# How the expert loop's Pool program waits for a finished tile before sending it to the output

A Trainium2 kernel in raw Bass, reviewed for correctness before it was run.

## The reference

~~~python
import numpy as np
import jax
import jax.numpy as jnp
def _softmax(x, axis=-1):
    return jax.nn.softmax(x, axis=axis)
def _gelu(x):
    return jax.nn.gelu(x, approximate=True)
def _silu(x):
    return jax.nn.silu(x)
def _sigmoid(x):
    return jax.nn.sigmoid(x)
def _layernorm(x, axis=-1, eps=1e-05):
    m = jnp.mean(x, axis=axis, keepdims=True)
    v = jnp.var(x, axis=axis, keepdims=True)
    return (x - m) / jnp.sqrt(v + eps)
def _scatter_add(tgt, idx, src, axis=0):
    return tgt.at[idx].add(src)
def _segment_sum(src, seg, n):
    return jax.ops.segment_sum(src, seg, n)
kernel_name = 'mk_flamingo_gated_d1_seqx_r2_066b34'
def setup_inputs(seed: int=0):
    np.random.seed(seed)
    _w = jnp.asarray
    def _rec_inputs():
        import jax
        import jax.numpy as jnp
        _rk = jax.random.key(seed)
        x = -0.0002928 + 1 * jax.random.normal(jax.random.fold_in(_rk, 1), (8, 512, 512), jnp.float32)
        _lenS = 512 - jax.random.randint(jax.random.fold_in(_rk, 7), (8,), 0, max(1, 512 // 4) + 1, jnp.int32)
        _lenS2 = 512 - jax.random.randint(jax.random.fold_in(_rk, 8), (8,), 0, max(1, 512 // 4) + 1, jnp.int32)
        _ctx_1024P = jax.random.normal(jax.random.fold_in(_rk, 11), (8, 16, 512), jnp.float32)
        _ctx_1024c = jax.random.dirichlet(jax.random.fold_in(_rk, 511), 0.3 * jnp.ones((16,), jnp.float32), (8, 512))
        _ctx_1024t = jnp.einsum('bsk,bkd->bsd', _ctx_1024c, _ctx_1024P)
        _ctx_1024t = _ctx_1024t * jax.lax.rsqrt(jnp.mean(jnp.square(_ctx_1024t)) + 1e-12) * 0.953939
        ctx_1024 = -1.39393e-06 + 0.999914 * (_ctx_1024t + 0.3 * jax.random.normal(jax.random.fold_in(_rk, 611), (8, 512, 512), jnp.float32))
        _g = jax.random.normal(jax.random.fold_in(_rk, 9001), (2, 1), jnp.float32)
        _g = jnp.sign(_g) * jnp.maximum(jnp.abs(_g), 1.0) + (_g == 0) * 1.0
        g_xattn = _g[0]
        g_ffn = _g[1]
        return (x, ctx_1024, g_xattn, g_ffn)
    x, ctx_1024, g_xattn, g_ffn = _rec_inputs()
    def _L0_xattn_setup():
        import jax, jax.numpy as jnp
        import numpy as np
        EMB = 512
        HEADS = 16
        HEAD_DIM = EMB // HEADS
        key = jax.random.key(seed)
        ks = jax.random.split(key, 11)
        B, S = (2, 1024)
        scale = 1.0 / np.sqrt(EMB)
        inp = {'query': jax.random.normal(ks[0], (B, S, EMB), jnp.float32), 'key': jax.random.normal(ks[1], (B, S, EMB), jnp.float32), 'value': jax.random.normal(ks[2], (B, S, EMB), jnp.float32), 'Wq': jax.random.normal(ks[3], (EMB, EMB), jnp.float32) * scale, 'bq': jnp.zeros((EMB,), jnp.float32), 'Wk': jax.random.normal(ks[4], (EMB, EMB), jnp.float32) * scale, 'bk': jnp.zeros((EMB,), jnp.float32), 'Wv': jax.random.normal(ks[5], (EMB, EMB), jnp.float32) * scale, 'bv': jnp.zeros((EMB,), jnp.float32), 'Wo': jax.random.normal(ks[6], (EMB, EMB), jnp.float32) * scale, 'bo': jnp.zeros((EMB,), jnp.float32)}
        return inp
    _L0_xattn_all = _L0_xattn_setup()
    _L0_xattn_in = {k: v for k, v in _L0_xattn_all.items() if k in ('Wq', 'bq', 'Wk', 'bk', 'Wv', 'bv', 'Wo', 'bo')}
    del _L0_xattn_all
    def _L0_ffn_setup():
        import jax, jax.numpy as jnp
        import numpy as np
        B, S, H, E = (4, 1024, 512, 8)
        key = jax.random.key(seed)
        k1, k2, k3 = jax.random.split(key, 3)
        scale_w = 1.0 / np.sqrt(H)
        return {'x': jax.random.normal(k1, (B, S, H), dtype=jnp.float32), 'router_w': jax.random.normal(k2, (H, E), dtype=jnp.float32) * scale_w, 'router_b': jnp.zeros((E,), dtype=jnp.float32), 'expert_w': jax.random.normal(k3, (E, H, H), dtype=jnp.float32) * scale_w, 'expert_b': jnp.zeros((E, H), dtype=jnp.float32)}
    _L0_ffn_all = _L0_ffn_setup()
    _L0_ffn_in = {k: v for k, v in _L0_ffn_all.items() if k in ('router_w', 'router_b', 'expert_w', 'expert_b')}
    del _L0_ffn_all
    return {'x': x, 'ctx_1024': ctx_1024, 'g_xattn': g_xattn, 'g_ffn': g_ffn, 'L0_xattn_Wq': _L0_xattn_in['Wq'], 'L0_xattn_bq': _L0_xattn_in['bq'], 'L0_xattn_Wk': _L0_xattn_in['Wk'], 'L0_xattn_bk': _L0_xattn_in['bk'], 'L0_xattn_Wv': _L0_xattn_in['Wv'], 'L0_xattn_bv': _L0_xattn_in['bv'], 'L0_xattn_Wo': _L0_xattn_in['Wo'], 'L0_xattn_bo': _L0_xattn_in['bo'], 'L0_ffn_router_w': _L0_ffn_in['router_w'], 'L0_ffn_router_b': _L0_ffn_in['router_b'], 'L0_ffn_expert_w': _L0_ffn_in['expert_w'], 'L0_ffn_expert_b': _L0_ffn_in['expert_b']}
def reference(x, ctx_1024, g_xattn, g_ffn, L0_xattn_Wq, L0_xattn_bq, L0_xattn_Wk, L0_xattn_bk, L0_xattn_Wv, L0_xattn_bv, L0_xattn_Wo, L0_xattn_bo, L0_ffn_router_w, L0_ffn_router_b, L0_ffn_expert_w, L0_ffn_expert_b):
    import jax
    import jax.numpy as jnp
    def _L0_xattn_ref(query, key, value, Wq, bq, Wk, bk, Wv, bv, Wo, bo):
        import jax, jax.numpy as jnp
        import numpy as np
        EMB = 512
        HEADS = 16
        HEAD_DIM = EMB // HEADS
        B, S, _ = query.shape
        Q = query @ Wq.T + bq
        K = key @ Wk.T + bk
        V = value @ Wv.T + bv
        Q = Q.reshape(B, S, HEADS, HEAD_DIM).transpose(0, 2, 1, 3)
        K = K.reshape(B, S, HEADS, HEAD_DIM).transpose(0, 2, 1, 3)
        V = V.reshape(B, S, HEADS, HEAD_DIM).transpose(0, 2, 1, 3)
        scores = jnp.einsum('bhqd,bhkd->bhqk', Q, K) / jnp.sqrt(jnp.asarray(HEAD_DIM, Q.dtype))
        attn = jax.nn.softmax(scores, axis=-1)
        ctx = jnp.einsum('bhqk,bhkd->bhqd', attn, V)
        ctx = ctx.transpose(0, 2, 1, 3).reshape(B, S, EMB)
        return ctx @ Wo.T + bo
    def _L0_ffn_ref(x, router_w, router_b, expert_w, expert_b):
        import jax, jax.numpy as jnp
        import numpy as np
        B, S, H, E = (4, 1024, 512, 8)
        b, s, h = x.shape
        xt = x.reshape(b * s, h)
        logits = xt @ router_w + router_b
        probs = jax.nn.softmax(logits, axis=-1)
        gate = jnp.max(probs, axis=-1)
        idx = jnp.argmax(probs, axis=-1)
        out_all = jnp.einsum('th,ehd->ted', xt, expert_w) + expert_b[None, :, :]
        e_out = jnp.take_along_axis(out_all, idx[:, None, None], axis=1)[:, 0, :]
        y = gate[:, None] * e_out
        return y.reshape(b, s, h)
    x = x + jnp.tanh(g_xattn[0]) * _L0_xattn_ref(_layernorm(x, axis=-1), ctx_1024, ctx_1024, L0_xattn_Wq, L0_xattn_bq, L0_xattn_Wk, L0_xattn_bk, L0_xattn_Wv, L0_xattn_bv, L0_xattn_Wo, L0_xattn_bo)
    x = x + jnp.tanh(g_ffn[0]) * _L0_ffn_ref(_layernorm(x, axis=-1), L0_ffn_router_w, L0_ffn_router_b, L0_ffn_expert_w, L0_ffn_expert_b)
    return x
_drawn_inputs = setup_inputs
def setup_inputs(seed=0):
    import zlib
    import numpy as np
    out = dict(_drawn_inputs(seed))
    spreads = {'L0_xattn_bq': (0.0, 0.1),
     'L0_xattn_bk': (0.0, 0.1),
     'L0_xattn_bv': (0.0, 0.1),
     'L0_xattn_bo': (0.0, 0.1),
     'L0_ffn_router_b': (0.0, 0.1),
     'L0_ffn_expert_b': (0.0, 0.1)}
    factors = {}
    for name, (base, spread) in spreads.items():
        noise = np.random.default_rng([zlib.crc32(name.encode()), seed]).standard_normal(out[name].shape)
        drawn = base * np.exp(spread * noise) if base else spread * noise
        out[name] = jnp.asarray(drawn.astype(out[name].dtype))
    for name, factor in factors.items():
        out[name] = (out[name] * factor).astype(out[name].dtype)
    return out
~~~

## The kernel before

This version passed the check below.

Parts that the change does not touch are left out, as marked.

~~~python
from contextlib import ExitStack
import concourse.bass as bass
from concourse import mybir
F32 = mybir.dt.float32
F32R = mybir.dt.float32r
BF16 = mybir.dt.bfloat16
I32 = mybir.dt.int32
U32 = mybir.dt.uint32
ALU = mybir.AluOpType
ACT = mybir.ActivationFunctionType
AX = mybir.AxisListType
B, S, D = 8, 512, 512
HEADS, HD = 16, 32
E = 8
P = 128
NT = S // P
NF = D // P
HG = P // HD
TOKENS = B * S
SCALE = 1.0 / float(HD) ** 0.5
EPS = 1e-5
ROW = D + 3
MAXROW = 3 * HD
TILES = 40
STEPS = [
# ... lines 26 to 30 left out
THROUGH_JB = {"V", "SUM", "SC", "NM", "NMP", "Q", "K", "OP", "T", "RT", "RL", "RS", "RC", "MT"}
LOADS = ["R0", "R1", "C0", "C1", "C2", "R2", "C3", "R3", "X0", "X1", "X2", "X3"]
CONSUMER = {"R": ("OP", 0), "C": ("T", 0), "X": ("T", NT)}
NSLOT = 3
SLOTS = 4
# ... lines 36 to 46 left out
def load_count(name):
    same = [x for x in LOADS if x[0] == name[0] and slot_of(x) == slot_of(name)]
    return len(same), same.index(name)
def wait(eng, sem, per, b, offset, alone=None):
    if isinstance(b, int):
        if per * b + offset > 0:
            eng.wait_ge(sem, per * b + offset)
    else:
        assert per + offset > 0
        value = b * per + offset
        if alone is not None:
            value = eng.snap(value)
            eng.wait_ge(alone, 1)
        eng.wait_ge(sem, value)
def tenant_before(name, first, last):
    loads = [m for m in LOADS if not (first and m[0] == "R") and not (last and m[0] != "R")]
# ... lines 63 to 66 left out
def build(nc, x, ctx, g_xattn, g_ffn, wq, bq, wk, bk, wv, bv, wo, bo, rw, rb, ew, eb, out):
    rows_dram = nc.dram_tensor("rows", [TOKENS, ROW], F32, kind="Internal").ap()
    lists_dram = nc.dram_tensor("lists", [E * TOKENS, 1], F32, kind="Internal").ap()
    out_rows = out.rearrange("b s d -> (b s) d")
    with ExitStack() as keep:
        def kept(name, shape, dt=F32):
            return keep.enter_context(nc.sbuf_tensor(name, shape, dt))
# ... lines 74 to 78 left out
def attention_part(nc, keep, x, ctx, g_xattn, g_ffn, wq, bq, wk, bk, wv, bv, wo, bo, rw, rb, rows_dram, lists_dram,
                   counts, ident, ew):
    with ExitStack() as es:
        attention_only = ExitStack()
        def kept(name, shape, dt=F32):
            return keep.enter_context(nc.sbuf_tensor(name, shape, dt))
        def sb(name, shape, dt=F32):
            return attention_only.enter_context(nc.sbuf_tensor(name, shape, dt))
        def ps(name, shape):
            return es.enter_context(nc.psum_tensor(name, shape, F32))
        def sem(name):
            return es.enter_context(nc.semaphore(name))
# ... lines 91 to 149 left out
        nat = [probs[:, 0], probs[:, 1], psum_keys[:, :, :], values[:, :, :]]
        def wait_staged(eng, name, b):
            n, k = load_count(name)
            wait(eng, staged[name], 16 * n, b, 16 * (k + 1))
        def late(kind, u4):
            return u4 - 1 if kind == "NM" else u4 - 2
        def target(c):
            return (0, c + 2) if c < 2 else (1, c - 2)
        def skipped(kind, c, first, last):
# ... lines 159 to 165 left out
            return False
        def steps(b, first=False, last=False):
            for c in range(4):
                before_c = sum(split(item)[0] in THROUGH_JB for step in STEPS[:c] for item in step)
                for kind, n, j in with_banks(STEPS[c]):
                    if not skipped(kind, c, first, last):
                        yield c, kind, n, None if j is None else (j + before_c) % 2
        def all_batches(eng, body):
            body(0, first=True)
            with eng.Fori(1, B - 1) as b:
                body(b)
            body(B - 1, last=True)
        OPENING = "T0 T1 T2 LX0 T3 LX1 T4 LX2 T5 LX3 T6 T7 Q K".split()
        OPENING_2 = ["MT", "Q", "K"]
        CLOSING = ["OU", "SUM", "SC", "NM"]
        EPILOGUE = ("OP0 LR0 OP1 RT0 LR1 RL0 W0 RS0 RT1 RC0 RL1 W1 RS1 OP2 RC1 LR2 W2 OP3 RT2 LR3 RL2 W3 RS2 RT3 RC2 "
                    "RL3 W4 RS3 W5 RC3 W6 W7").split()
        def sync_program(sp, attention):
            def load(name, b):
# ... lines 185 to 188 left out
                sp.dma_start(stage[slot_of(name)][:], rows_of).then_inc(staged[name], 16)
            def load_after(kind, n, b, first=False, last=False):
                for name in LOADS:
                    before, there = tenant_before(name, first, last)
                    if there and before and (CONSUMER[before[0]][0], CONSUMER[before[0]][1] + int(before[1])) == (kind, n):
# ... lines 194 to 197 left out
                        load(name, b)
            def first_loads(b, first=False, last=False):
                wait(sp, s["t_mm"], 8, b, 8 if not isinstance(b, int) or b < B else 0, s["began"])
                for name in LOADS:
# ... lines 202 to 243 left out
            for i, v in enumerate((bq, bk, bv)):
                sp.dma_start(bias[:, i, :], v.rearrange("(c p) -> p c", p=P), allow_slow_non_contiguous=True).then_inc(s["c_in0"], 16)
            sp.dma_start(g_all[:, 0:1], g_xattn.partition_broadcast(P)).then_inc(s["c_in0"], 16)
            sp.dma_start(g_all[:, 1:2], g_ffn.partition_broadcast(P)).then_inc(s["c_in0"], 16)
# ... lines 248 to 256 left out
            stack(1, 0, 0)
            def body(b, first=False, last=False):
                first_loads(b, first, last)
                for c, kind, n, j in steps(b, first, last):
# ... lines 261 to 268 left out
        def tensor_program(pe, attention):
# ... lines 270 to 277 left out
            def jb_free(j):
                if free[j] is not None:
                    wait(pe, *free[j])
            def jb_held(j, sem_, per, b, offset):
                free[j] = (sem_, per, b, offset)
            def item(kind, n, c, b, db=0, j=None):
                u4 = 4 * db + c
                if kind == "A":
                    if n < NT:
                        if n == 0:
                            wait(pe, s["max_rows_in"], 128, b, 32 * (u4 + 1))
                        for h2 in range(2):
                            wait(pe, s["exp_done"], 32, b, 8 * u4 + 2 * n + h2 - 1)
                            for h in (2 * h2, 2 * h2 + 1):
                                last = nc.tensor.matmul(
                                    sc[:, h, :], k_stack[c % 2][0:MAXROW + 2, h * S + n * P:h * S + (n + 1) * P],
                                    q_stack[c % 2][0:MAXROW + 2, h * S:(h + 1) * S], start=True, stop=True)
                            last.then_inc(s["st_done"], 1)
                    if n >= 1:
# ... lines 297 to 307 left out
                elif kind == "M":
# ... lines 309 to 313 left out
                    nc.tensor.matmul(mb[:], q_stack[st][0:MAXROW, n * P:(n + 1) * P],
                                     k_stack[st][0:MAXROW, h * S:(h + 1) * S], start=True, stop=True)\
                        .then_inc(s["ms_done"], 1)
                elif kind == "MT":
# ... lines 318 to 321 left out
                elif kind == "SUM":
                    wait(pe, s["acc_done"], 24, b, 6 * (u4 - 1) + 6)
                    jb_free(j)
                    for h in range(HG):
                        last = nc.tensor.matmul(jbs[j][h * HD:(h + 1) * HD, :], ones[:], psum_keys[:, h, :],
                                                start=True, stop=True)
                    last.then_inc(s["sum_mm"], 1)
                    jb_held(j, s["sum_used"], 4, b, u4)
# ... lines 330 to 383 left out
                elif kind == "RL":
                    wait(pe, s["rt_done"], NT, b, -NT + n + 1)
                    jb_free(j)
                    for k in range(NF):
                        last = nc.tensor.matmul(jbs[j][k * HD:(k + 1) * HD, 0:P], rw_pad[:, k, :], x2_t[:, k, :],
                                                start=True, stop=True)
                    last.then_inc(s["rl_mm"], 1)
                    jb_held(j, s["rl_done"], NT, b, -NT + n + 1)
                elif kind == "RS":
                    wait(pe, s["rl_done"], NT, b, -NT + n + 1)
                    jb_free(j)
                    nc.tensor.matmul(jbs[j][:, 0:E], part[:], sel[:], start=True, stop=True).then_inc(s["rs_mm"], 1)
                    jb_held(j, s["rs_done"], NT, b, -NT + n + 1)
                elif kind == "RC":
                    wait(pe, s["oh_done"], NT, b, -NT + n + 1)
                    jb_free(j)
                    nc.tensor.matmul(jbs[j][:, 0:E], before[:], chosen[:], start=True, stop=True)
                    nc.tensor.matmul(jbs[j][:, E:2 * E], ones_b[:], chosen[:], start=True, stop=True).then_inc(s["rc_mm"], 1)
                    jb_held(j, s["rc_done"], NT, b, -NT + n + 1)
            def wait_staged_pe(name, b, db):
# ... lines 404 to 426 left out
            for kind, n, j in with_banks(OPENING_2):
                item(kind, n, 1 if kind != "MT" else -1, 0, 0, j)
            def body(b, first=False, last=False):
                mt_bank = [j for c, kind, n, j in steps(0) if kind == "MT"][-1]
                if not first:
# ... lines 432 to 445 left out
        def scalar_program(act, attention):
# ... lines 447 to 532 left out
            for kind, n, j in with_banks(OPENING_2):
                item(kind, n, 1 if kind != "MT" else -1, 0, 0, j)
            def body(b, first=False, last=False):
                for c, kind, n, j in steps(b, first, last):
                    if kind in ("Q", "K"):
# ... lines 538 to 546 left out
        def vector_program(dve, attention):
            def chain(sem_, per, b, offset):
                k = [0]
                def link(ins, alone=None):
                    k[0] += 1
                    assert k[0] <= per[1]
                    ins.then_inc(sem_, 1)
                    wait(dve, sem_, per[0] * per[1], b, offset * per[1] + k[0], alone)
                return link
            def layernorm_stats(link, src, st):
                nc.vector.bn_stats(st[:, 0:6], src)
                nc.vector.drain()
                link(nc.vector.bn_aggr(st[:, 6:8], st[:, 0:6]))
                link(nc.vector.tensor_scalar(st[:, 11:12], st[:, 6:7], -1.0, None, ALU.mult))
                return nc.vector.tensor_scalar(st[:, 8:9], st[:, 7:8], EPS, None, ALU.add)
            def item(kind, n, c, b, db=0, j=None):
                u4 = 4 * db + c
# ... lines 564 to 580 left out
                elif kind in ("NM", "NMP"):
# ... lines 582 to 586 left out
                    nc.vector.scalar_tensor_tensor(heads_lo[:, g % 4, :], heads_raw[:], bias[:, 2, g % 4:g % 4 + 1],
                                                   heads_hi[:, g % 4, :].bitcast(F32), ALU.add, ALU.subtract)\
                        .then_inc(s["nm_done"], 1)
                elif kind == "W":
# ... lines 591 to 593 left out
                elif kind in ("Q", "K"):
                    i = 0 if kind == "Q" else 1
                    wait(dve, s["hi_done"], 8, b, 2 * u4 + i + 1)
                    nc.vector.scalar_tensor_tensor(qk_lo[:, i, :], jbs[j][:], bias[:, i, c:c + 1],
                                                   qk_hi[:, i, :].bitcast(F32), ALU.add, ALU.subtract)\
                        .then_inc(s["lo_done"], 1)
                elif kind == "LX":
# ... lines 601 to 610 left out
                elif kind == "OP":
# ... lines 612 to 615 left out
                    nc.vector.scalar_tensor_tensor(row[n % 2][:, 0:D], jbs[j][:], tanh_g[:, 0:1], stage[slot_of(name)][:],
                                                   ALU.mult, ALU.add).then_inc(s["x1_done"], 1)
                elif kind == "LR":
                    link = chain(s["lr_chain"], (NT, 2), b, n - NT)
# ... lines 620 to 625 left out
                elif kind == "RS":
                    link = chain(s["rs_chain"], (NT, 8), b, n - NT)
                    wait(dve, s["rs_mm"], NT, b, -NT + n + 1)
                    link(nc.vector.tensor_tensor(rt[:, 0:8], jbs[j][:, 0:E], rb_all[:], ALU.add))
                    link(nc.vector.tensor_reduce(rt[:, 16:17], rt[:, 0:8], AX.X, ALU.max))
                    nc.vector.tensor_scalar(rt[:, 17:18], rt[:, 16:17], -1.0, None, ALU.mult).then_inc(s["rs_done"], 1)
                    link(nc.vector.tensor_scalar(rt[:, 24:32], rt[:, 0:8], rt[:, 16:17], float(-E), ALU.is_equal, ALU.mult))
                    link(nc.vector.tensor_tensor(rt[:, 32:40], rt[:, 24:32], numbers[:], ALU.add))
                    link(nc.vector.tensor_reduce(rt[:, 20:21], rt[:, 32:40], AX.X, ALU.min))
                    link(nc.vector.tensor_scalar(rt[:, 40:48], rt[:, 32:40], rt[:, 20:21], None, ALU.is_equal))
# ... lines 636 to 639 left out
                elif kind == "RC":
                    link = chain(s["rc_chain"], (NT, 6), b, n - NT)
                    wait(dve, s["rc_mm"], NT, b, -NT + n + 1)
                    link(nc.vector.tensor_tensor(rt[:, 48:56], jbs[j][:, 0:E], counts[:], ALU.add))
                    link(nc.vector.tensor_tensor(rt[:, 56:64], rt[:, 48:56], rt[:, 40:48], ALU.mult))
                    link(nc.vector.tensor_tensor(counts[:], jbs[j][:, E:2 * E], counts[:], ALU.add))
                    link(nc.vector.reduce_sum(rt[:, 64:65], rt[:, 56:64], axis=AX.X))
                    wait(dve, s[f"listed{n % 2}"], 32, b, -32 + 16 * (n // 2) + 16)
                    link(nc.vector.tensor_copy(token_of[n % 2][:], token[:]))
                    link(nc.vector.tensor_scalar(token[:], token[:], float(P), None, ALU.add))
                    nc.vector.tensor_copy(dest[n % 2][:], rt[:, 64:65]).then_inc(s["rc_done"], 1)
            if not attention:
# ... lines 652 to 676 left out
            for kind, n, j in with_banks(OPENING_2):
                item(kind, n, 1 if kind != "MT" else -1, 0, 0, j)
            def body(b, first=False, last=False):
                for c, kind, n, j in steps(b, first, last):
                    if kind in ("Q", "K"):
# ... lines 682 to 688 left out
            for kind, n, j in with_banks(CLOSING):
                item(kind, n, 0, B, 0, j)
        def gpsimd_program(pool, attention):
            def item(kind, n, c, b, db=0, j=None):
                u4 = 4 * db + c
                if kind == "A" and 1 <= n < NT:
                    for h2 in range(2):
                        two = slice(2 * h2, 2 * h2 + 2)
                        wait(pool, s["exp_done"], 32, b, 8 * u4 + 2 * n + h2 + 1, s["began"])
                        if n == 1:
                            wait(pool, s["sum_mm"], 4, b, u4, s["began"])
                            in0 = probs[:, 0, two, :]
                        else:
                            wait(pool, s["acc_done"], 24, b, 6 * u4 + 2 * (n - 2) + h2 + 1, s["began"])
                            in0 = psum_keys[:, two, :]
                        nc.gpsimd.tensor_tensor(psum_keys[:, two, :], in0, probs[:, n % 2, two, :], ALU.add)\
                            .then_inc(s["acc_done"], 1)
                elif kind == "LX":
                    wait(pool, s["lx_var"], NT, b, NT * db + n + 1, s["began"])
                    st = st1[n % 2]
                    nc.gpsimd.tensor_tensor(st[:, 9:10], st[:, 8:9], minus_half[:], ALU.pow).then_inc(s["lx_rstd"], 1)
                    wait(pool, s["lx_rstd"], NT, b, NT * db + n + 1, s["began"])
                    nc.gpsimd.tensor_tensor(st[:, 10:11], st[:, 9:10], st[:, 11:12], ALU.mult).then_inc(s["lx_pow"], 1)
                elif kind == "LR":
                    wait(pool, s["lr_var"], NT, b, -NT + n + 1, s["began"])
                    st = st2[n % 2]
                    nc.gpsimd.tensor_tensor(st[:, 9:10], st[:, 8:9], minus_half[:], ALU.pow).then_inc(s["lr_rstd"], 1)
                    wait(pool, s["lr_rstd"], NT, b, -NT + n + 1, s["began"])
                    nc.gpsimd.tensor_tensor(st[:, 10:11], st[:, 9:10], st[:, 11:12], ALU.mult).then_inc(s["lr_pow"], 1)
                elif kind == "OP":
                    name = f"R{n}"
                    m, k = load_count(name)
                    wait(pool, staged[name], 16 * m, b, -16 * m + 16 * (k + 1), s["began"])
                    tile = stage[slot_of(name)]
                    nc.gpsimd.tensor_tensor(tile[:], tile[:], gbo[:], ALU.add).then_inc(s["xb_done"], 1)
                elif kind == "RC":
                    wait(pool, s["rc_done"], NT, b, -NT + n + 1, s["began"])
                    nc.gpsimd.indirect_dma_start(
                        out=lists_dram[:, :], out_offset=bass.IndirectOffsetOnAxis(ap=dest[n % 2][:, 0:1].bitcast(U32), axis=0),
                        in_=token_of[n % 2][:, :], in_offset=None).then_inc(s[f"listed{n % 2}"], 16)
            if not attention:
                for kind, n, j in with_banks(EPILOGUE):
                    item(kind, n, 0, B)
                for j in range(2):
                    pool.wait_ge(s[f"listed{j}"], 16 + 32 * B)
                return
            empty = x2[:, 0:E * TOKENS // P]
            nc.gpsimd.memset(empty, float(TOKENS)).then_inc(s["empty"], 1)
            pool.wait_ge(s["empty"], 1)
            halves = lists_dram.rearrange("(h p f) a -> h p (f a)", h=2, p=P)
            for j in range(2):
                pool.dma_start(halves[j], empty[:, 0:E * TOKENS // P // 2]).then_inc(s[f"listed{j}"], 16)
            nc.gpsimd.memset(ident[:], 0.0).then_inc(s["p_const"], 1)
            pool.wait_ge(s["p_const"], 1)
            nc.gpsimd.affine_select(out=ident[:], in_=ident[:], compare_op=ALU.not_equal, fill=1.0, base=0,
                                    pattern=[[-1, P]], channel_multiplier=1).then_inc(s["p_const"], 1)
            nc.gpsimd.iota(numbers[:], [[1, E]], base=0, channel_multiplier=0,
                           allow_small_or_imprecise_dtypes=True).then_inc(s["p_const"], 1)
            nc.gpsimd.iota(token[:], [[0, 1]], base=0, channel_multiplier=1,
                           allow_small_or_imprecise_dtypes=True).then_inc(s["p_const"], 1)
            nc.gpsimd.iota(counts[:], [[TOKENS, E]], base=0, channel_multiplier=0,
                           allow_small_or_imprecise_dtypes=True).then_inc(s["p_const"], 1)
            nc.gpsimd.memset(minus_half[:], -0.5).then_inc(s["p_const"], 1)
            nc.gpsimd.memset(sel[:], 0.0).then_inc(s["p_const"], 1)
            pool.wait_ge(s["p_const"], 7)
            for k in range(NF):
                nc.gpsimd.affine_select(out=sel[:], in_=sel[:], compare_op=ALU.not_equal, fill=1.0, base=-k * HD,
                                        pattern=[[-1, E]], channel_multiplier=1).then_inc(s["p_const"], 1)
                pool.wait_ge(s["p_const"], 8 + k)
            nc.gpsimd.memset(before[:], 1.0).then_inc(s["p_const"], 1)
            pool.wait_ge(s["p_const"], 12)
            nc.gpsimd.affine_select(out=before[:], in_=before[:], compare_op=ALU.is_gt, fill=0.0, base=0,
                                    pattern=[[1, P]], channel_multiplier=-1).then_inc(s["p_init"], 1)
            pool.wait_ge(s["p_const"], 12)
            for kind, n, j in with_banks(OPENING):
                item(kind, n, 0, 0)
            pool.wait_ge(s["p_init"], 2)
            def body(b, first=False, last=False):
                for c, kind, n, j in steps(b, first, last):
                    item(kind, n, c, b, 1 if kind == "LX" else 0)
            all_batches(nc.gpsimd, body)
        with nc.Block() as block:
            block.sync(lambda eng: sync_program(eng, True))
            block.tensor(lambda eng: tensor_program(eng, True))
            block.scalar(lambda eng: scalar_program(eng, True))
            block.vector(lambda eng: vector_program(eng, True))
            block.gpsimd(lambda eng: gpsimd_program(eng, True))
        attention_only.close()
        e_hi = kept("e_hi", [P, E, NF, D], F32R)
        e_lo = kept("e_lo", [P, E, NF, D], F32R)
        with nc.sbuf_tensor("raw0", [P, NF, D], F32) as raw0, nc.sbuf_tensor("raw1", [P, NF, D], F32) as raw1, \
                nc.Block() as block:
            raw = [raw0, raw1]
            block.sync(lambda eng: sync_program(eng, False))
            block.tensor(lambda eng: tensor_program(eng, False))
            block.scalar(lambda eng: scalar_program(eng, False))
            block.vector(lambda eng: vector_program(eng, False))
            block.gpsimd(lambda eng: gpsimd_program(eng, False))
        return dict(e_hi=e_hi, e_lo=e_lo, row=row, stage=stage, x2=x2, heads_hi=heads_hi, heads_lo=heads_lo)
def expert_part(nc, kept_tiles, eb, rows_dram, lists_dram, counts, ident, out_rows):
    with ExitStack() as es:
        def sb(name, shape, dt=F32):
            return es.enter_context(nc.sbuf_tensor(name, shape, dt))
        def ps(name, shape):
            return es.enter_context(nc.psum_tensor(name, shape, F32))
        def sem(name):
            return es.enter_context(nc.semaphore("e_" + name))
        e_hi, e_lo = kept_tiles["e_hi"], kept_tiles["e_lo"]
        xt_hi = [kept_tiles["heads_hi"][:, :, i * P:(i + 1) * P] for i in range(SLOTS)]
        xt_lo = [kept_tiles["heads_lo"][:, :, i * P:(i + 1) * P] for i in range(SLOTS)]
        got = kept_tiles["row"] + [sb(f"got{i}", [P, ROW]) for i in range(2, SLOTS)]
        done = kept_tiles["stage"] + [kept_tiles["x2"]]
        xe = [sb(f"xe{i}", [P, D]) for i in range(2)]
        eb_all = sb("eb_all", [P, E, D])
        small = sb("small", [P, 6, E])
        plan = sb("plan", [P, 8])
        one = sb("one", [P, E])
        tiles_i = sb("tiles_i", [P, E], I32)
        number = sb("number", [P, E])
        lane = sb("lane", [P, 1])
        list_row = sb("list_row", [P, 1], I32)
        tokens = sb("tokens", [P, P])
        expert_i = sb("expert_i", [1, P], I32)
        src_i = sb("src_i", [P, TILES], I32)
        dst_i = sb("dst_i", [P, TILES], I32)
        index = [sb(f"index{i}", [P, 1], I32) for i in range(SLOTS)]
        target = [sb(f"target{i}", [P, 1], I32) for i in range(SLOTS)]
        tp = [ps(f"tp{i}", [P, NF * P]) for i in range(2)]
        yb = [ps(f"yb{i}", [P, D]) for i in range(SLOTS)]
        s = {n: sem(n) for n in ("eb_in", "const", "chain", "src_ready", "plan_ready", "xe", "tp", "hi", "lo", "y",
                                 "row_ready", "tokens_in", "tokens_ok", "plan_mm", "y1", "fin")
             + tuple(f"in{i}" for i in range(SLOTS)) + tuple(f"out{i}" for i in range(SLOTS))}
        block = es.enter_context(nc.Block())
        TURNS = TILES // SLOTS
        def at(eng, sem_, turn, j, t_off=0, alone=False):
            if isinstance(turn, int):
                t = SLOTS * turn + j + t_off
                if 0 <= t < TILES:
                    eng.wait_ge(sem_, t + 1)
            else:
                value = turn * SLOTS + (j + t_off + 1)
                if alone:
                    value = eng.snap(value)
                    eng.wait_ge(s["const"], 1)
                eng.wait_ge(sem_, value)
        def at_dma(eng, name, turn, j, t_off=0):
            slot, back = (j + t_off) % SLOTS, (j + t_off) // SLOTS
            if isinstance(turn, int):
                if turn + back >= 0:
                    eng.wait_ge(s[f"{name}{slot}"], 16 * (turn + back + 1))
            else:
                eng.wait_ge(s[f"{name}{slot}"], turn * 16 + 16 * (back + 1))
        def exists(turn, j, t_off):
            return not isinstance(turn, int) or 0 <= SLOTS * turn + j + t_off < TILES
        def run(engine, body):
            for j in range(SLOTS):
                body(0, j)
            with engine.Fori(1, TURNS - 1) as turn:
                for j in range(SLOTS):
                    body(turn, j)
            for j in range(SLOTS):
                body(TURNS - 1, j)
        @block.sync
        def _(sp):
            sp.dma_start(eb_all[:, :, :], eb.partition_broadcast(P)).then_inc(s["eb_in"], 16)
        @block.scalar
        def _(act):
            def normalise(turn, j, ahead):
                if exists(turn, j, ahead):
                    slot = (j + ahead) % SLOTS
                    g = got[slot]
                    at_dma(act, "in", turn, j, ahead)
                    at(act, s["tp"], turn, j, ahead - 2)
                    nc.scalar.activation(xe[slot % 2][:], g[:, 0:D], ACT.Identity, scale=g[:, D:D + 1],
                                         bias=g[:, D + 1:D + 2]).then_inc(s["xe"], 1)
            def high(turn, j, ahead):
                if exists(turn, j, ahead):
                    slot = (j + ahead) % SLOTS
                    at(act, s["tp"], turn, j, ahead)
                    at(act, s["y"], turn, j, ahead - SLOTS)
                    nc.scalar.activation(xt_hi[slot], tp[slot % 2][:, :].rearrange("p (k q) -> p k q", q=P), ACT.Copy)\
                        .then_inc(s["hi"], 1)
            normalise(0, 0, 0)
            high(0, 0, 0)
            normalise(0, 0, 1)
            def body(turn, j):
                high(turn, j, 1)
                normalise(turn, j, 2)
            run(nc.scalar, body)
        @block.vector
        def _(dve):
            k = [0]
            def link(ins):
                k[0] += 1
                ins.then_inc(s["chain"], 1)
                dve.wait_ge(s["chain"], k[0])
            dve.wait_ge(s["const"], 2)
            cnt, ntl, end, tmp, past, past_tiles = (small[:, i, :] for i in range(6))
            link(nc.vector.memset(one[:], 1.0))
            link(nc.vector.scalar_tensor_tensor(cnt, number[:], float(-TOKENS), counts[:], ALU.mult, ALU.add))
            link(nc.vector.tensor_scalar(tmp, cnt, 1.0 / P, (P - 1.0) / P - (P - 1.0) / (2 * P), ALU.mult, ALU.add))
            link(nc.vector.tensor_copy(tiles_i[:], tmp))
            link(nc.vector.tensor_copy(ntl, tiles_i[:]))
            link(nc.vector.tensor_tensor_scan(end, one[:], ntl, 0.0, ALU.mult, ALU.add))
            tile, expert, start, bad, in_list, t1 = (plan[:, i:i + 1] for i in range(6))
            link(nc.vector.tensor_scalar(t1, lane[:], 1.0, end[:, E - 1:E], ALU.add, ALU.min))
            link(nc.vector.tensor_scalar(tile, t1, 1.0, None, ALU.subtract))
            link(nc.vector.tensor_scalar(past, end, tile, None, ALU.is_le))
# ... lines 897 to 899 left out
            link(nc.vector.tensor_tensor(in_list, tile, start, ALU.subtract))
            link(nc.vector.scalar_tensor_tensor(in_list, expert, float(TOKENS // P), in_list, ALU.mult, ALU.add))
            nc.vector.tensor_copy(list_row[:], in_list).then_inc(s["row_ready"], 1)
            link(nc.vector.tensor_tensor(bad, lane[:], tile, ALU.is_gt))
            link(nc.vector.tensor_scalar(bad, bad, float(2 * TOKENS), None, ALU.mult))
            dve.wait_ge(s["tokens_in"], 16)
            nc.vector.tensor_scalar(tokens[:], tokens[:], bad, None, ALU.add).then_inc(s["tokens_ok"], 1)
            dve.wait_ge(s["plan_mm"], 1)
            nc.vector.tensor_scalar(src_i[:], tp[0][:, 0:TILES], float(TOKENS - 1), None, ALU.min).then_inc(s["src_ready"], 1)
# ... lines 909 to 915 left out
            def low(turn, j, ahead):
                if exists(turn, j, ahead):
                    slot = (j + ahead) % SLOTS
                    at(dve, s["hi"], turn, j, ahead)
                    nc.vector.tensor_tensor(xt_lo[slot], tp[slot % 2][:, :].rearrange("p (k q) -> p k q", q=P),
                                            xt_hi[slot].bitcast(F32), ALU.subtract).then_inc(s["lo"], 1)
            def body(turn, j):
# ... lines 923 to 930 left out
                nc.vector.tensor_copy(target[j][:], dst_i[:, bass.ds(t, 1)])
                at(dve, s["y"], turn, j)
                nc.vector.tensor_tensor(done[j][:], yb[j][:], eb_all[:, bass.ds(e, 1), :].rearrange("p a d -> p (a d)"),
                                        ALU.add).then_inc(s["y1"], 1)
                at(dve, s["y1"], turn, j)
                nc.vector.scalar_tensor_tensor(done[j][:], done[j][:], g[:, D + 2:D + 3], g[:, 0:D], ALU.mult, ALU.add)\
                    .then_inc(s["fin"], 1)
            low(0, 0, 0)
            run(nc.vector, body)
        @block.tensor
        def _(pe):
# ... lines 942 to 946 left out
            def turn_over(turn, j, ahead):
                if exists(turn, j, ahead):
                    slot = (j + ahead) % SLOTS
                    at(pe, s["xe"], turn, j, ahead)
                    at(pe, s["lo"], turn, j, ahead - 2)
                    for i in range(NF):
                        last = nc.tensor.transpose(tp[slot % 2][:, i * P:(i + 1) * P],
                                                   xe[slot % 2][:, i * P:(i + 1) * P], ident[:])
                    last.then_inc(s["tp"], 1)
            def body(turn, j):
                turn_over(turn, j, 1)
                e = nc.tensor.value_load(expert_i[0:1, bass.ds(SLOTS * turn + j, 1)], min_val=0, max_val=E - 1)
                at(pe, s["hi"], turn, j)
                at(pe, s["lo"], turn, j)
                at(pe, s["y1"], turn, j, -SLOTS)
                for i in range(NF):
                    for n, (a, w) in enumerate(((xt_hi, e_hi), (xt_lo, e_hi), (xt_hi, e_lo))):
                        last = nc.tensor.matmul(yb[j][:], a[j][:, i, :],
                                                w[:, bass.ds(e, 1), i, :].rearrange("p a d -> p (a d)"),
                                                start=(i == 0 and n == 0), stop=(i == NF - 1 and n == 2))
                last.then_inc(s["y"], 1)
            turn_over(0, 0, 0)
            run(nc.tensor, body)
        @block.gpsimd
        def _(pool):
            nc.gpsimd.iota(number[:], [[1, E]], base=0, channel_multiplier=0,
                           allow_small_or_imprecise_dtypes=True).then_inc(s["const"], 1)
            nc.gpsimd.iota(lane[:], [[0, 1]], base=0, channel_multiplier=1,
                           allow_small_or_imprecise_dtypes=True).then_inc(s["const"], 1)
            pool.wait_ge(s["row_ready"], 1)
            lists = lists_dram.rearrange("(r q) a -> r (q a)", q=P)
            nc.gpsimd.indirect_dma_start(
                out=tokens[:, :], out_offset=None, in_=lists,
                in_offset=bass.IndirectOffsetOnAxis(ap=list_row[:, 0:1].bitcast(U32), axis=0)).then_inc(s["tokens_in"], 16)
            def gather(turn, j, ahead):
                if exists(turn, j, ahead):
                    slot = (j + ahead) % SLOTS
                    nc.gpsimd.indirect_dma_start(
                        out=got[slot][:, :], out_offset=None, in_=rows_dram[:, :],
                        in_offset=bass.IndirectOffsetOnAxis(ap=index[slot][:, 0:1].bitcast(U32), axis=0))\
                        .then_inc(s[f"in{slot}"], 16)
            def send(turn, j, back):
                slot = (j - back) % SLOTS
                nc.gpsimd.indirect_dma_start(
                    out=out_rows[:, :],
                    out_offset=bass.IndirectOffsetOnAxis(ap=target[slot][:, 0:1].bitcast(U32), axis=0),
                    in_=done[slot][:, :], in_offset=None, bounds_check=TOKENS - 1, oob_is_err=False)\
                    .then_inc(s[f"out{slot}"], 16)
            pool.wait_ge(s["plan_ready"], 2)
            for i in range(SLOTS - 1):
                gather(0, i, 0)
            def body(turn, j):
                if exists(turn, j, -1):
                    at(pool, s["fin"], turn, j, -1, alone=True)
                    if not isinstance(turn, int):
                        nc.gpsimd.drain()
                    send(turn, j, 1)
                gather(turn, j, SLOTS - 1)
            run(nc.gpsimd, body)
            pool.wait_ge(s["fin"], TILES)
            send(TURNS, 0, 1)
            for j in range(SLOTS):
                pool.wait_ge(s[f"out{j}"], 16 * TURNS)
_INS = ["x", "ctx_1024", "g_xattn", "g_ffn", "L0_xattn_Wq", "L0_xattn_bq", "L0_xattn_Wk", "L0_xattn_bk",
        "L0_xattn_Wv", "L0_xattn_bv", "L0_xattn_Wo", "L0_xattn_bo", "L0_ffn_router_w", "L0_ffn_router_b",
        "L0_ffn_expert_w", "L0_ffn_expert_b"]
def kernel(**inputs):
    import numpy as np
    import concourse.bacc as bacc
    from concourse.bass_utils import run_bass_kernel_spmd
    nc = bacc.Bacc("TRN2", target_bir_lowering=False, num_devices=1)
    arrays, args = {}, []
    for name in _INS:
        a = np.ascontiguousarray(inputs[name])
        arrays[f"in_{name}"] = a
        args.append(nc.dram_tensor(f"in_{name}", a.shape, mybir.dt.from_np(a.dtype), kind="ExternalInput").ap())
    out = nc.dram_tensor("out_x", [B, S, D], F32, kind="ExternalOutput").ap()
    build(nc, *args, out)
    r = run_bass_kernel_spmd(nc, [arrays], core_ids=[0])
    return r.results[0]["out_x"]
~~~

## The change

In the counted loop of the expert part, the Pool engine must wait until VectorE has finished a tile before it scatters that tile to the output rows. The change drops the snapped value and the extra always-satisfied wait. The register-valued wait on `fin` becomes an ordinary one, as on the other engines. A tiny add on Pool into a new `spare` column replaces the drain, giving the wait an engine instruction to sit in front of before the indirect DMA is issued.

~~~diff
--- before.py
+++ after.py
@@ -805,8 +805,9 @@
         one = sb("one", [P, E])
         tiles_i = sb("tiles_i", [P, E], I32)
         number = sb("number", [P, E])
         lane = sb("lane", [P, 1])
+        spare = sb("spare", [P, 1])
         list_row = sb("list_row", [P, 1], I32)
         tokens = sb("tokens", [P, P])
         expert_i = sb("expert_i", [1, P], I32)
         src_i = sb("src_i", [P, TILES], I32)
@@ -819,19 +820,15 @@
                                  "row_ready", "tokens_in", "tokens_ok", "plan_mm", "y1", "fin")
              + tuple(f"in{i}" for i in range(SLOTS)) + tuple(f"out{i}" for i in range(SLOTS))}
         block = es.enter_context(nc.Block())
         TURNS = TILES // SLOTS
-        def at(eng, sem_, turn, j, t_off=0, alone=False):
+        def at(eng, sem_, turn, j, t_off=0):
             if isinstance(turn, int):
                 t = SLOTS * turn + j + t_off
                 if 0 <= t < TILES:
                     eng.wait_ge(sem_, t + 1)
             else:
-                value = turn * SLOTS + (j + t_off + 1)
-                if alone:
-                    value = eng.snap(value)
-                    eng.wait_ge(s["const"], 1)
-                eng.wait_ge(sem_, value)
+                eng.wait_ge(sem_, turn * SLOTS + (j + t_off + 1))
         def at_dma(eng, name, turn, j, t_off=0):
             slot, back = (j + t_off) % SLOTS, (j + t_off) // SLOTS
             if isinstance(turn, int):
                 if turn + back >= 0:
@@ -996,11 +993,11 @@
             for i in range(SLOTS - 1):
                 gather(0, i, 0)
             def body(turn, j):
                 if exists(turn, j, -1):
-                    at(pool, s["fin"], turn, j, -1, alone=True)
+                    at(pool, s["fin"], turn, j, -1)
                     if not isinstance(turn, int):
-                        nc.gpsimd.drain()
+                        nc.gpsimd.tensor_tensor(spare[:], lane[:], lane[:], ALU.add)
                     send(turn, j, 1)
                 gather(turn, j, SLOTS - 1)
             run(nc.gpsimd, body)
             pool.wait_ge(s["fin"], TILES)
~~~

## The check

The check is the build for the chip, then a run in the instruction-level simulator with its race detector on. The run must end, and the outputs must be finite and agree with the reference within bounds. The ways it can end:

A. it passes
B. a data race: two accesses to the same memory (SBUF, PSUM or DRAM) that nothing orders, a PSUM bank conflict among them
C. a semaphore race: a wait that different increments can meet, or an increment or clear that is not ordered with a wait and can change what the wait sees
D. deadlock or hang: instructions wait on each other for ever, whether the build finds the cycle, the simulator stops, or the run times out
E. NaN or inf turns up in an output or on the way
F. wrong values: finite, but they differ from the reference by more than the check allows
G. a read of memory that was never written or still holds another tile's data, or an access out of bounds
H. the build refuses the kernel: no space, an operand or instruction that the hardware rules do not allow, or a check of the builder such as low-precision accumulation
I. the chip stops the program with an error

## The review, before the run

The change touches only the Pool program of `expert_part`, the helper `at` and the new `spare` column. Places are taken in order of risk.

**`spare`, written by Pool.** `nc.gpsimd.tensor_tensor(spare[:], lane[:], lane[:], ALU.add)` runs whenever `turn` is not an integer. `Fori(1, TURNS - 1)` covers turns 1 to 8 with four bodies each, so there are 32 writes of the same [128, 1] bytes. None carries `then_inc`, and no wait names them.

Look for an indirect order between write t and write t+1. Between them stand `send`, `gather` and the wait for the next `fin` value.
- That `fin` comes from VectorE's last op on tile t+1. Its rows were gathered in body t-2, before write t.
- It therefore says nothing about write t having finished.
- The output semaphore `out{slot}` returns only when a slot is reused, four tiles later. It reports the DMA, not the add.

Only Pool program order stands between two writes of `spare`. The rest of the file does not rely on program order between dependent Pool instructions:
- `pow` into `st[:, 9:10]` is followed by a wait on `lx_rstd` before the multiply on the same partitions.
- `psum_keys` waits on `acc_done`.
- Each `affine_select` waits on `p_const`.

VectorE uses `link`, or a drain between `bn_stats` and `bn_aggr`. The removed drain wrote nothing, so it had no such exposure. On silicon the value is harmless, because nobody reads `spare` and each Q7 core keeps its own partitions. A strict detector would still see two unordered writes to one address.

**`lane`, read by Pool.** It is written by Pool's own iota, which increments `const`. VectorE runs `dve.wait_ge(s["const"], 2)` before it increments `row_ready`, and Pool waits `row_ready` before the loop. The read is ordered although the `const` wait in `at` is gone. VectorE only reads `lane`, so there is no conflict there.

**`fin` arithmetic.** `at(pool, s["fin"], turn, j, -1)` waits for `turn * 4 + j`. Body (turn, j) sends tile `4*turn + j - 1`, whose completion is increment `4*turn + j`, so the count is exact. The first dynamic value is 4. VectorE increments `fin` once per tile, 40 in all, and the last wait is `TILES`. No deadlock appears.

**`done`, `target`, `got`.** The wait still precedes `send` on the Pool stream, so the scatter reads `done[slot]` and `target[slot]` after VectorE's final op. `target` has no increment of its own and is covered by the later `fin` increment of the same engine, unchanged. `gather(turn, j, 3)` refills slot `(j+3) % 4`, the slot just finished. Its old rows were read by the op that raised `fin`, so this is safe.

**Dropping `alone`.** ACT, VectorE and PE in this part already use register-valued waits without a snap. Every register wait shown on Pool used the extra one, so a builder objection to a wait attached to a Pool instruction cannot be excluded. The attention part does place Pool adds directly after register waits.

**Space, shapes, numerics.** One extra [128, 1] float column is negligible. The add has matching fp32 operands, all in SBUF, which Pool may access. Output values do not depend on it, and no NaN or uninitialised read is introduced.

The place that deserves least trust is the repeated unsynchronised write to `spare`. Whether the check accepts two same-engine writes on program order alone decides the result, and no line of code orders them.

A 37%, B 50%, C 3%, D 3%, E 0%, F 1%, G 1%, H 4%, I 1%.

Forecast: B.

## The result

The version failed with a data race.

~~~text
RaceCondition: Single-core race (core 0)
WRITE(spare) without proper synchronization with prior op WRITE(spare) which is Pool instruction #419, but this WRITE is only synchronized with Pool instructions through #407.
Prior Instruction I-8063 :  PL TensorTensor wait:S[e_fin]>=R[Pool_tmp_8060] out=[dt.float32@spare_set:[[1, 128], [1, 1]]] in=[dt.float32@lane_set:[[1, 128], [1, 1]], dt.float32@lane_set:[[1, 128], [1, 1]]] op=AluOpType.add 
Current Instruction I-8073 :  PL TensorTensor wait:S[e_fin]>=R[Pool_tmp_8070] out=[dt.float32@spare_set:[[1, 128], [1, 1]]] in=[dt.float32@lane_set:[[1, 128], [1, 1]], dt.float32@lane_set:[[1, 128], [1, 1]]] op=AluOpType.add 
~~~

## The repair

A later version passed the same check. Against the failing version:

~~~diff
--- before.py
+++ after.py
@@ -811,19 +811,20 @@
         tokens = sb("tokens", [P, P])
         expert_i = sb("expert_i", [1, P], I32)
         src_i = sb("src_i", [P, TILES], I32)
         dst_i = sb("dst_i", [P, TILES], I32)
         index = [sb(f"index{i}", [P, 1], I32) for i in range(SLOTS)]
         target = [sb(f"target{i}", [P, 1], I32) for i in range(SLOTS)]
         tp = [ps(f"tp{i}", [P, NF * P]) for i in range(2)]
         yb = [ps(f"yb{i}", [P, D]) for i in range(SLOTS)]
         s = {n: sem(n) for n in ("eb_in", "const", "chain", "src_ready", "plan_ready", "xe", "tp", "hi", "lo", "y",
-                                 "row_ready", "tokens_in", "tokens_ok", "plan_mm", "y1", "fin")
+                                 "row_ready", "tokens_in", "tokens_ok", "plan_mm", "y1", "fin",
+                                 "paced")
              + tuple(f"in{i}" for i in range(SLOTS)) + tuple(f"out{i}" for i in range(SLOTS))}
         block = es.enter_context(nc.Block())
         TURNS = TILES // SLOTS
         def at(eng, sem_, turn, j, t_off=0):
             if isinstance(turn, int):
                 t = SLOTS * turn + j + t_off
                 if 0 <= t < TILES:
                     eng.wait_ge(sem_, t + 1)
             else:
@@ -988,21 +989,21 @@
                     out=out_rows[:, :],
                     out_offset=bass.IndirectOffsetOnAxis(ap=target[slot][:, 0:1].bitcast(U32), axis=0),
                     in_=done[slot][:, :], in_offset=None, bounds_check=TOKENS - 1, oob_is_err=False)\
                     .then_inc(s[f"out{slot}"], 16)
             pool.wait_ge(s["plan_ready"], 2)
             for i in range(SLOTS - 1):
                 gather(0, i, 0)
             def body(turn, j):
                 if exists(turn, j, -1):
+                    at(pool, s["paced"], turn, j, -2)
                     at(pool, s["fin"], turn, j, -1)
-                    if not isinstance(turn, int):
-                        nc.gpsimd.tensor_tensor(spare[:], lane[:], lane[:], ALU.add)
+                    nc.gpsimd.tensor_tensor(spare[:], lane[:], lane[:], ALU.add).then_inc(s["paced"], 1)
                     send(turn, j, 1)
                 gather(turn, j, SLOTS - 1)
             run(nc.gpsimd, body)
             pool.wait_ge(s["fin"], TILES)
             send(TURNS, 0, 1)
             for j in range(SLOTS):
                 pool.wait_ge(s[f"out{j}"], 16 * TURNS)
 _INS = ["x", "ctx_1024", "g_xattn", "g_ffn", "L0_xattn_Wq", "L0_xattn_bq", "L0_xattn_Wk", "L0_xattn_bk",
         "L0_xattn_Wv", "L0_xattn_bv", "L0_xattn_Wo", "L0_xattn_bo", "L0_ffn_router_w", "L0_ffn_router_b",
~~~

## Which parts matter

Each of these was run through the same check:

- only the part of the repair at lines 820 to 820 (from `"row_ready", "tokens_in", "tokens_ok", "plan_mm", "y1", "fin")`) of the failing version: failed with a data race, as before

## Why

**The fault.** The line `nc.gpsimd.tensor_tensor(spare[:], lane[:], lane[:], ALU.add)` writes the same [128, 1] bytes each time the Pool loop body runs with a register-valued `turn`. With `TURNS` = 10, `Fori(1, TURNS - 1)` covers turns 1 to 8, and each turn has four bodies, so there are 32 writes. None has a `then_inc`, so no semaphore wait can name its completion. The `nc.gpsimd.drain()` it replaced had no output and could not collide with itself.

**Order of events.** Number the bodies k = 4*turn + j.
- Body k waits `fin` >= k, writes `spare`, sends tile k-1 and gathers tile k+3.
- Body k+1 waits `fin` >= k+1, which is raised by VectorE's last op on tile k.
- Tile k was gathered in body k-3, so that wait reaches back to the gather issued in body k-3. It says nothing of the add in body k.

The message has this shape. Both instructions are adds into `spare` carrying `wait:S[e_fin]>=R[...]`. The earlier one is Pool instruction #419, and the later one is "only synchronized with Pool instructions through #407". The detector does not take Pool program order as an order between the two writes. The message does not name #407 or give loop trips.

**The repair.** Two body lines work together:
- `.then_inc(s["paced"], 1)` gives each add a completion count.
- `at(pool, s["paced"], turn, j, -2)` makes body k wait for `paced` >= k-1 before its own add.

The repair also removes `if not isinstance(turn, int):`. The add now runs in every body with k from 1 to 39, so exactly k-1 adds precede the add of body k. Body 1 has no wait, since t = -1. Body 4, the first in the loop, waits for 3. Body 39 waits for 38. The adds of bodies 1, 2 and 3 supply the 3 that body 4 needs. With the `if` kept around the add alone and the offset unchanged, body 2 would wait for 1 with none counted, and Pool would hang (not run).

The new name `"paced"` only creates the semaphore. That part alone was run and failed with the same race, so the ordering lies in the body lines. They need the name, because `s["paced"]` would otherwise have no entry (not run). The line `at(pool, s["fin"], turn, j, -1)` is unchanged and was not at fault.

**Cure or silence.** The repair puts a real completion wait between successive writes, so it removes the race itself. It does not change any output, because the code never reads `spare`.

**Not settled.** Restoring `nc.gpsimd.drain()` while keeping the simplified `at` was not run. So it is not shown whether the dropped `alone` path, with its `snap` and its `const` wait, was needed. The passing repair does without it, but with an add in front of each send made in `body`.

## On a chip

Most likely only the checker objects: `spare` is never read, and every write stores the same sum of an unchanging `lane`. The Trainium skill's "GPSIMD Engine Reference" says each Q7 core works on its own 16 partitions and that the danger between consecutive Pool instructions is a read of partitions another core wrote, which does not occur here. This rests on that page and the code; no chip run is shown.

## The review in hindsight

The review forecast the right letter and named the right buffer. The deciding step was to look for an indirect order between two successive writes. It noted that the next `fin` comes from a tile whose "rows were gathered in body t-2, before write t", so that count cannot vouch for write t.

It then compared the new line with the file's habit of putting a semaphore wait between dependent Pool instructions, as with `lx_rstd`, `acc_done` and `p_const`. That is good evidence, readable before any run, that Pool program order is not relied on here.

The count of 32 writes and the `fin` arithmetic hold. Its finding that `lane`, `done`, `target` and `got` are safe agrees with the repair passing without touching them. The chance left on H for a register wait attached to a Pool instruction did not come true: the message shows that wait on the add itself. No real flaw stands out.

## What to carry to other kernels

When a dummy instruction is added inside a loop to carry a wait or fill time, treat its output as a buffer: find what orders each write with the next one. A write without a semaphore increment, repeated on Pool, was reported as a race although nobody reads the bytes. A wait on another engine's later result does not by itself cover Pool work issued after the work that result depended on. If the dummy is made to count itself, check that it runs in every body the wait's arithmetic assumes.
